# A change to a kernel

A Trainium2 kernel in raw Bass. Each change is traced through the code before it is run; then its result is given, and at the end why.

## The inputs

The reference program's inputs, by name, type and shape:

~~~text
r_gnn_feature: float32 [512, 128]
ids: int32 [512, 33]
tbl_0: float32 [12500, 128]
tbl_1: float32 [1000, 128]
tbl_2: float32 [1000, 128]
tbl_3: float32 [12500, 128]
tbl_4: float32 [1000, 128]
tbl_5: float32 [12500, 128]
tbl_6: float32 [1000, 128]
tbl_7: float32 [1000, 128]
tbl_8: float32 [1250, 128]
tbl_9: float32 [125000, 128]
tbl_10: float32 [1250, 128]
tbl_11: float32 [12500, 128]
tbl_12: float32 [1000, 128]
tbl_13: float32 [1000, 128]
tbl_14: float32 [1000, 128]
tbl_15: float32 [12500, 128]
tbl_16: float32 [12500, 128]
tbl_17: float32 [1000, 128]
tbl_18: float32 [1250, 128]
tbl_19: float32 [1000, 128]
tbl_20: float32 [1250, 128]
tbl_21: float32 [1250, 128]
tbl_22: float32 [1250, 128]
tbl_23: float32 [1250, 128]
tbl_24: float32 [1250, 128]
tbl_25: float32 [12500, 128]
tbl_26: float32 [12500, 128]
tbl_27: float32 [1250, 128]
tbl_28: float32 [1250, 128]
tbl_29: float32 [1250, 128]
tbl_30: float32 [1250, 128]
tbl_31: float32 [1250, 128]
tbl_32: float32 [1000, 128]
W_top1: float32 [384, 512]
b_top1: float32 [512]
W_top2: float32 [512, 256]
b_top2: float32 [256]
W_top3: float32 [256, 1]
L0_rec_attn_W: float32 [128, 128]
L0_rec_attn_b: float32 [128]
~~~

## The kernel

This version passes the check below. Lines that stand in the diff are not repeated here, as marked.

~~~python
from contextlib import ExitStack
import concourse.bass as bass
from concourse import mybir
F32 = mybir.dt.float32
I32 = mybir.dt.int32
ALU = mybir.AluOpType
ACT = mybir.ActivationFunctionType
AX = mybir.AxisListType
P = 128
FIELDS = 33
HOPS = FIELDS // 2
WIDE = FIELDS + HOPS
PAIRS = FIELDS * HOPS
HALF = PAIRS // 2
BATCH = 512
TILES = BATCH // P
QUADS = 4
STEPS = P // QUADS
BAND = FIELDS * WIDE
GROUP = 3
GPB = 3
ROWS = GROUP * GPB
POOLS = P // ROWS
LEFT = P - POOLS * ROWS
POOL_N = POOLS + 1
CHUNK = 4
CHUNKS = FIELDS // CHUNK + 1
BANKF = 512
# ... lines 29 to 35 stand in the diff
def flat(tensor_ap, offset, dims):
    return bass.AP(tensor=tensor_ap.tensor, offset=offset, ap=dims)
def build(nc, gnn, ids, tables, w_top1, b_top1, w_top2, b_top2, w_top3, attn_w, attn_b, out):
    fields_dram = nc.dram_tensor("fields_scratch", (BATCH * FIELDS, P), F32, kind="Internal").ap()
    band_dram = nc.dram_tensor("band_scratch", (P, BAND), F32, kind="Internal").ap()
    with ExitStack() as ctx:
        def sb(name, shape, dtype=F32):
            return ctx.enter_context(nc.sbuf_tensor(name, shape, dtype))
        def sem(name):
            return ctx.enter_context(nc.semaphore(name))
        idx = sb("idx", [P, TILES, FIELDS], I32)
        ring = sb("ring", [P, 2 * CHUNK, P])
        e_t = [sb(f"e_t{i}", [P, P, WIDE]) for i in range(2)]
        inner = sb("inner", [P, 2, QUADS, PAIRS])
        fm = sb("fm", [P, 2, QUADS, PAIRS])
        gnn_nat = sb("gnn_nat", [P, TILES, P])
        gnn_t = sb("gnn_t", [P, BATCH])
        attn_w_nat = sb("attn_w_nat", [P, P])
        attn_w_t = sb("attn_w_t", [P, P])
        ident = sb("ident", [P, P])
        gnn_diag = sb("gnn_diag", [P, STEPS, QUADS, 32])
        gnn_col = sb("gnn_col", [P, 2, QUADS, 32])
        neg_max = sb("neg_max", [P, 1])
        exp_sum = sb("exp_sum", [P, 1])
        inv_sum = sb("inv_sum", [P, 1])
        exps = sb("exps", [P, PAIRS])
        attn = sb("attn", [P, PAIRS])
        zeros = sb("zeros", [P, BAND])
# ... lines 64 to 76 stand in the diff
        x_ps = ctx.enter_context(nc.psum_tensor("x_ps", [P, 4, BANKF], F32))
        s_ps = ctx.enter_context(nc.psum_tensor("s_ps", [P, 2, BANKF], F32))
# ... lines 79 to 84 stand in the diff
        cleared = sem("cleared")
        bands_zeroed = sem("bands_zeroed")
        setup_turned = sem("setup_turned")
        setup_copied = sem("setup_copied")
        gathered = [sem(f"gathered{i}") for i in range(2)]
        stored = [sem(f"stored{i}") for i in range(2)]
        turned = sem("turned")
        turn_copied = sem("turn_copied")
        diag_ready = sem("diag_ready")
        inner_ready = sem("inner_ready")
        col_ready = sem("col_ready")
        x_ready = sem("x_ready")
        fm_ready = sem("fm_ready")
        scores_done = sem("scores_done")
        max_ready = sem("max_ready")
        exp_done = sem("exp_done")
        inv_ready = sem("inv_ready")
        attn_ready = sem("attn_ready")
        band_stored = sem("band_stored")
        pool_loaded = [sem(f"pool_loaded{i}") for i in range(2)]
        pool_done = sem("pool_done")
        pool_read = sem("pool_read")
        pool_summed = sem("pool_summed")
        mlp_done = sem("mlp_done")
# ... lines 109 to 114 stand in the diff
        pool_per_batch = 16 * (1 + GROUP)
        pool_per_tile = [pool_per_batch * (POOLS // 2) + 16 * (1 + LEFT), pool_per_batch * (POOLS // 2)]
        def gathered_by(t, c):
            if c == CHUNKS - 1:
                return gathered_per_tile[0] * (t + 1)
            return gathered_per_tile[c % 2] * t + 16 * CHUNK * (c // 2 + 1)
        block = ctx.enter_context(nc.Block())
        @block.sync
        def _(sp):
# ... lines 124 to 131 stand in the diff
                    flat(fields_dram, t * P * FIELDS * P + c * (CHUNK * P), [[FIELDS * P, P], [1, width * P]]),
                    ring[:, half * CHUNK:half * CHUNK + width, :].rearrange("p f d -> p (f d)"),
                ).then_inc(stored[half], 16)
            def store_tile(t):
                with sp.Fori(0, CHUNKS // 2) as i:
                    for half in range(2):
# ... lines 138 to 144 stand in the diff
                             flat(fields_dram, (t * P + row) * (FIELDS * P),
                                  [[P, GROUP * FIELDS], [GROUP * FIELDS * P, GPB], [1, P]])
                             ).then_inc(pool_loaded[slot], 16)
                for r in range(GROUP):
                    sp.dma_start(band[r * FIELDS:(r + 1) * FIELDS, slot, :, r, :],
                                 flat(band_dram, row * BAND + r * BAND,
# ... lines 151 to 174 stand in the diff
                             ).then_inc(pool_loaded[0], 16)
                for r in range(LEFT):
# ... lines 177 to 189 stand in the diff
        @block.gpsimd
        def _(pool):
            pool.memset(ident[:, :], 0.0).then_inc(ident_zero, 1)
            pool.wait_ge(ident_zero, 1)
            pool.affine_select(out=ident[:, :], in_=ident[:, :], compare_op=ALU.not_equal, fill=1.0, base=0,
                               pattern=[[-1, P]], channel_multiplier=1).then_inc(ident_ready, 1)
            pool.wait_ge(ids_loaded, 16)
# ... lines 197 to 203 stand in the diff
                    for j in range(min(CHUNK, FIELDS - CHUNK * c)):
                        field = CHUNK * c + j
                        pool.indirect_dma_start(
                            ring[:, half * CHUNK + j, :], None, tables[field],
                            bass.IndirectOffsetOnAxis(ap=idx[:, t, field:field + 1], axis=0),
                        ).then_inc(gathered[half], 16)
# ... lines 210 to 253 stand in the diff
                pe.matmul(m_ps[:, 0, 0:LEFT * WIDE], rows[0:LEFT * FIELDS, 0, 0, :],
                          band[0:LEFT * FIELDS, 0, 0, 0:LEFT, :].rearrange("p r w -> p (r w)"),
                          start=True, stop=True).then_inc(pool_done, 1)
            def mlp_layer1(t):
# ... lines 258 to 282 stand in the diff
            pe.transpose(m_ps[:, 0, 0:P], attn_w_nat[:, :], ident[:, :]).then_inc(setup_turned, 1)
            for t in range(TILES):
                mm = pe.transpose(m_ps[:, 1, t * P:(t + 1) * P], gnn_nat[:, t, :], ident[:, :])
# ... lines 286 to 292 stand in the diff
                if t > 0:
                    scores(base - 1, 1, stop=True)
                pair_products(base + 1, 1)
# ... lines 296 to 301 stand in the diff
                if t > 0:
                    for s in (POOL_AT, POOL_AT + 1):
                        pair_products(base + s, s % 2)
                        scores(base + s - 1, (s - 1) % 2)
# ... lines 306 to 425 stand in the diff
                dve.tensor_copy(gnn_col[:, slot, :, :],
                                flat(gnn_diag[:, :, :, :], m * (QUADS * 32), [[STEPS * QUADS * 32, P], [32, QUADS], [1, 32]])
                                ).then_inc(col_ready, 1)
            def copy_chunk(t, field, half, width, count, again):
                dve.wait_ge(turned, count)
                src = flat(m_ps[:, :, :], half * BANKF, [[2 * BANKF, P], [1, P], [P, width]])
                e = e_t[t % 2][:, :, :]
                cp = dve.tensor_copy(flat(e, field, [[P * WIDE, P], [WIDE, P], [1, width]]), src)
# ... lines 434 to 491 stand in the diff
                    normalise(t - 1)
# ... lines 493 to 534 stand in the diff
    import numpy as np
    import concourse.bacc as bacc
    from concourse.bass_utils import run_bass_kernel_spmd
    nc = bacc.Bacc("TRN2", target_bir_lowering=False, num_devices=1)
    arrays, ap = {}, {}
    for name in _INS:
        a = np.ascontiguousarray(inputs[name])
        arrays[f"in_{name}"] = a
        ap[name] = nc.dram_tensor(f"in_{name}", a.shape, mybir.dt.from_np(a.dtype), kind="ExternalInput").ap()
    out = nc.dram_tensor("out_y", (BATCH, 1), F32, kind="ExternalOutput").ap()
    build(nc, ap["r_gnn_feature"], ap["ids"], [ap[f"tbl_{f}"] for f in range(FIELDS)], ap["W_top1"], ap["b_top1"],
          ap["W_top2"], ap["b_top2"], ap["W_top3"], ap["L0_rec_attn_W"], ap["L0_rec_attn_b"], out)
    result = run_bass_kernel_spmd(nc, [arrays], core_ids=[0])
    return result.results[0]["out_y"]
~~~

## The check

Each version is built for the chip and then run in the instruction-level simulator with its race detector on. The run must end, and the outputs must be finite and agree with the reference within bounds. A version can fail by a data race, a semaphore race, a deadlock, NaN or inf, wrong values, a read of memory that it has not written, or a refusal by the build. The simulator fills memory that was never written with NaN and refuses most reads of bytes that still belong to an earlier tile.

## Change 1, to the kernel above

~~~diff
--- before.py
+++ after.py
@@ -29,7 +29,15 @@
 SCALE = 100.0
 POOL_AT = 4
 TRANS_AT = 20
-MLP_AT = 29
+MLP1_AT, MLP2_AT = 29, 31
+MLP3_AT = 1
+LAST = TILES - 1
+L_MLP1, L_MLP2, L_MLP3 = 21, 23, 24
+L_POOL_AT = 25
+STAGE_M = (0, 18, 28, STEPS)
+L_BATCHES = (0, 8, 12)
+TAIL_ROW = ROWS * L_BATCHES[2]
+TAIL_GROUPS = (P - TAIL_ROW) // GROUP
 LAG = 2
 H1, H2 = 512, 256
 K1, C1, C2 = 3, H1 // P, H2 // P
@@ -64,13 +72,17 @@
         rows = sb("rows", [GROUP * FIELDS, 2, GPB, P])
         band = sb("band", [GROUP * FIELDS, 2, GPB, GROUP, WIDE])
         pooled = sb("pooled", [P, ROWS * WIDE])
-        attn_out = sb("attn_out", [P, P])
+        tail_rows = sb("tail_rows", [GROUP * FIELDS, TAIL_GROUPS + 1, P])
+        tail_band = sb("tail_band", [GROUP * FIELDS, TAIL_GROUPS + 1, GROUP, WIDE])
+        attn_out = sb("attn_out", [P, 2, P])
         w1 = sb("w1", [P, K1, H1])
         w2 = sb("w2", [P, C1, H2])
         w3 = sb("w3", [P, C2])
         b1 = sb("b1", [P, C1])
         b2 = sb("b2", [P, C2])
         ab = sb("ab", [P, 1])
+        h1_gnn = sb("h1_gnn", [P, C1, BATCH])
+        h1_sum = sb("h1_sum", [P, C1, P])
         h1 = sb("h1", [P, C1, P])
         h2 = sb("h2", [P, C2, P])
         y = sb("y", [1, BATCH])
@@ -79,6 +91,7 @@
         m_ps = ctx.enter_context(nc.psum_tensor("m_ps", [P, 2, BANKF], F32))
         ids_loaded = sem("ids_loaded")
         gnn_loaded = sem("gnn_loaded")
+        biases_loaded = sem("biases_loaded")
         weights_loaded = sem("weights_loaded")
         ident_zero = sem("ident_zero")
         ident_ready = sem("ident_ready")
@@ -109,6 +122,11 @@
         h1_ready = sem("h1_ready")
         h2_ready = sem("h2_ready")
         y_ready = sem("y_ready")
+        gnn_layer_done = sem("gnn_layer_done")
+        gnn_layer_read = sem("gnn_layer_read")
+        h1_summed = sem("h1_summed")
+        tail_rows_loaded = sem("tail_rows_loaded")
+        tail_band_loaded = sem("tail_band_loaded")
         y_stored = sem("y_stored")
         gathered_per_tile = [16 * (FIELDS - CHUNK * (CHUNKS // 2)), 16 * CHUNK * (CHUNKS // 2)]
         stored_per_tile = [16 * (CHUNKS - CHUNKS // 2), 16 * (CHUNKS // 2)]
@@ -124,8 +142,6 @@
             sp.dma_start(idx[:, :, :], ids.rearrange("(t p) f -> p t f", p=P)).then_inc(ids_loaded, 16)
             sp.dma_start(attn_w_nat[:, :], attn_w).then_inc(gnn_loaded, 16)
             sp.dma_start(gnn_nat[:, :, :], gnn.rearrange("(t p) a -> p t a", p=P)).then_inc(gnn_loaded, 16)
-            sp.wait_ge(cleared, 1)
-            sp.dma_start(band_dram, zeros[:, :]).then_inc(bands_zeroed, 16)
             def store_chunk(t, c, half, width, count):
                 sp.wait_ge(gathered[half], count)
                 sp.dma_start(
@@ -138,7 +154,15 @@
                         store_chunk(t, 2 * i + half, half, CHUNK,
                                     gathered_per_tile[half] * t + 16 * CHUNK + 16 * CHUNK * i)
                 store_chunk(t, CHUNKS - 1, 0, 1, gathered_by(t, CHUNKS - 1))
-            def load_pool(t, k, slot, free_at, row):
+            def store_bands(stage, m0, m1):
+                sp.wait_ge(attn_ready, stage + 1)
+                for q in range(QUADS):
+                    sp.dma_start(flat(band_dram, (QUADS * m0 + q) * BAND + 1,
+                                      [[QUADS * BAND, m1 - m0], [WIDE + 1, FIELDS], [1, HOPS]]),
+                                 attn[32 * q + m0:32 * q + m1, :].rearrange("b (i k) -> b i k", k=HOPS)
+                                 ).then_inc(band_stored, 16)
+                sp.wait_ge(band_stored, 16 * QUADS * (stage + 1))
+            def load_pool(t, slot, free_at, row):
                 if free_at is not None:
                     sp.wait_ge(pool_done, free_at)
                 sp.dma_start(rows[:, slot, :, :],
@@ -151,24 +175,13 @@
                                       [[WIDE, FIELDS], [GROUP * BAND, GPB], [1, WIDE]])
                                  ).then_inc(pool_loaded[slot], 16)
             def pool_inputs(t):
-                if t == 0:
-                    sp.wait_ge(bands_zeroed, 16)
-                    sp.wait_ge(cleared, 3)
-                else:
-                    for slot in range(2):
-                        sp.wait_ge(pool_loaded[slot], pool_per_tile[slot] * t)
-                sp.wait_ge(attn_ready, t + 1)
-                sp.dma_start(flat(band_dram, 1, [[BAND, P], [WIDE + 1, FIELDS], [1, HOPS]]),
-                             attn[:, :].rearrange("b (i k) -> b i k", k=HOPS)).then_inc(band_stored, 16)
                 for half in range(2):
                     sp.wait_ge(stored[half], stored_per_tile[half] * (t + 1))
-                sp.wait_ge(band_stored, 16 * (t + 1))
                 for k in range(2):
-                    load_pool(t, k, k, POOL_N * t if t else None, ROWS * k)
+                    load_pool(t, k, POOL_N * t if t else None, ROWS * k)
                 with sp.Fori(1, POOLS // 2) as i:
                     for slot in range(2):
-                        load_pool(t, 2 * i + slot, slot, 2 * i + (POOL_N * t + slot - 1),
-                                  2 * ROWS * i + ROWS * slot)
+                        load_pool(t, slot, 2 * i + (POOL_N * t + slot - 1), 2 * ROWS * i + ROWS * slot)
                 sp.wait_ge(pool_done, POOL_N * t + POOLS - 1)
                 sp.dma_start(rows[0:LEFT * FIELDS, 0, 0, :],
                              flat(fields_dram, (t * P + POOLS * ROWS) * FIELDS * P, [[P, LEFT * FIELDS], [1, P]])
@@ -177,13 +190,37 @@
                     sp.dma_start(band[r * FIELDS:(r + 1) * FIELDS, 0, 0, r, :],
                                  flat(band_dram, (POOLS * ROWS + r) * BAND, [[WIDE, FIELDS], [1, WIDE]])
                                  ).then_inc(pool_loaded[0], 16)
+                for slot in range(2):
+                    sp.wait_ge(pool_loaded[slot], pool_per_tile[slot] * (t + 1))
             store_tile(0)
-            for t in range(TILES):
-                if t > 0:
-                    pool_inputs(t - 1)
-                if t + 1 < TILES:
-                    store_tile(t + 1)
-            pool_inputs(TILES - 1)
+            sp.wait_ge(cleared, 4)
+            sp.dma_start(band_dram, zeros[:, :]).then_inc(bands_zeroed, 16)
+            store_tile(1)
+            sp.wait_ge(bands_zeroed, 16)
+            for t in range(LAST):
+                store_bands(t, 0, STEPS)
+                pool_inputs(t)
+                if t + 2 < TILES:
+                    store_tile(t + 2)
+            for half in range(2):
+                sp.wait_ge(stored[half], stored_per_tile[half] * TILES)
+            first = (LAST * P + TAIL_ROW) * FIELDS * P
+            sp.dma_start(tail_rows[:, 0:TAIL_GROUPS, :],
+                         flat(fields_dram, first, [[P, GROUP * FIELDS], [GROUP * FIELDS * P, TAIL_GROUPS], [1, P]])
+                         ).then_inc(tail_rows_loaded, 16)
+            sp.dma_start(tail_rows[0:LEFT * FIELDS, TAIL_GROUPS, :],
+                         flat(fields_dram, first + TAIL_GROUPS * GROUP * FIELDS * P, [[P, LEFT * FIELDS], [1, P]])
+                         ).then_inc(tail_rows_loaded, 16)
+            for stage in range(2):
+                store_bands(LAST + stage, STAGE_M[stage], STAGE_M[stage + 1])
+                for k in range(L_BATCHES[stage], L_BATCHES[stage + 1]):
+                    load_pool(LAST, k % 2, POOL_N * LAST + max(k - 1, 0), ROWS * k)
+            store_bands(LAST + 2, STAGE_M[2], STAGE_M[3])
+            for r in range(GROUP):
+                groups = TAIL_GROUPS + (r < LEFT)
+                sp.dma_start(tail_band[r * FIELDS:(r + 1) * FIELDS, 0:groups, r, :],
+                             flat(band_dram, (TAIL_ROW + r) * BAND, [[WIDE, FIELDS], [GROUP * BAND, groups], [1, WIDE]])
+                             ).then_inc(tail_band_loaded, 16)
             sp.wait_ge(y_ready, TILES)
             sp.dma_start(out.rearrange("b o -> o b"), y[:, :]).then_inc(y_stored, 16)
             sp.wait_ge(y_stored, 16)
@@ -197,7 +234,7 @@
             for t in range(TILES):
                 for c in range(CHUNKS):
                     half = c % 2
-                    before = CHUNKS * t + (c - 2 if c >= 2 else c - 1 if c == 0 else c - 2)
+                    before = CHUNKS * t + (c - 1 if c == 0 else c - 2)
                     if before >= 0:
                         pool.wait_ge(turned, before + 1)
                         pool.wait_ge(stored[half], stored_per_tile[half] * t + 16 * (c // 2))
@@ -210,44 +247,47 @@
         @block.tensor
         def _(pe):
             def pair_products(n, slot, first=False):
-                pe.wait_ge(inner_ready, n + 1)
                 for q in range(QUADS):
-                    if not (first and q < 2):
-                        pe.wait_ge(fm_ready, QUADS * n + (q - 1))
+                    if first:
+                        pe.wait_ge(inner_ready, q + 1)
+                    elif q == 0:
+                        pe.wait_ge(inner_ready, QUADS * n + QUADS)
                     for h in range(2):
-                        mm = pe.matmul(x_ps[:, 2 * (q % 2) + h, 0:HALF], attn_w_t[:, :],
-                                       inner[:, slot, q, h * HALF:(h + 1) * HALF], start=True, stop=True)
-                    mm.then_inc(x_ready, 1)
+                        if not (first and q < 2):
+                            pe.wait_ge(fm_ready, 2 * QUADS * n + (2 * q + h - 3))
+                        pe.matmul(x_ps[:, 2 * (q % 2) + h, 0:HALF], attn_w_t[:, :],
+                                  inner[:, slot, q, h * HALF:(h + 1) * HALF], start=True, stop=True
+                                  ).then_inc(x_ready, 1)
             def scores(n, slot, start=False, stop=False):
-                pe.wait_ge(fm_ready, QUADS * n + QUADS)
+                pe.wait_ge(fm_ready, 2 * QUADS * n + 2 * QUADS)
                 pe.wait_ge(col_ready, n + 1)
                 for h in range(2):
                     for q in range(QUADS):
                         mm = pe.matmul(s_ps[32 * q:32 * q + 32, h, 0:HALF], gnn_col[:, slot, q, :],
                                        fm[:, slot, q, h * HALF:(h + 1) * HALF], start=start, stop=stop)
                 mm.then_inc(scores_done, 1)
-            def turn_chunk(t, c, half, width, count, copied):
+            def turn_chunk(half, width, count, copied):
                 pe.wait_ge(gathered[half], count)
                 if copied is not None:
                     pe.wait_ge(turn_copied, copied)
                 for j in range(width):
                     mm = pe.transpose(m_ps[:, half, j * P:(j + 1) * P], ring[:, half * CHUNK + j, :], ident[:, :])
                 mm.then_inc(turned, 1)
-            def pool_batch(loaded, slot):
+            def pool_batch(loaded, slot, read):
                 pe.wait_ge(pool_loaded[slot], loaded)
+                if read is not None:
+                    pe.wait_ge(pool_read, read)
                 for g in range(GPB):
                     mm = pe.matmul(m_ps[:, slot, g * GROUP * WIDE:(g + 1) * GROUP * WIDE], rows[:, slot, g, :],
                                    band[:, slot, g, :, :].rearrange("p r w -> p (r w)"), start=True, stop=True)
                 mm.then_inc(pool_done, 1)
             def pool_first(t, k):
-                if k == 0:
-                    pe.wait_ge(turn_copied, CHUNKS * min(t + 2, TILES))
-                    if t > 0:
+                if t > 0:
+                    if k == 0:
+                        pe.wait_ge(y_ready, t)
+                    else:
                         pe.wait_ge(h2_ready, C2 * t)
-                else:
-                    if t > 0:
-                        pe.wait_ge(y_ready, t)
-                pool_batch(pool_per_tile[k] * t + pool_per_batch, k)
+                pool_batch(pool_per_tile[k] * t + pool_per_batch, k, None)
             def pool_left(t):
                 pe.wait_ge(pool_loaded[0], pool_per_tile[0] * (t + 1))
                 pe.wait_ge(pool_read, POOL_N * t + POOLS - 1)
@@ -258,25 +298,21 @@
                 pe.wait_ge(pool_summed, POOL_N * (t + 1))
                 if t + 2 < TILES:
                     pe.wait_ge(turn_copied, CHUNKS * (t + 3) - 1)
-                g_cols = gnn_t[:, t * P:(t + 1) * P]
                 for c in range(C1):
-                    for n, (k, rhs) in enumerate(((0, g_cols), (2, g_cols), (1, attn_out[:, :]))):
-                        mm = pe.matmul(m_ps[:, 1, c * P:(c + 1) * P], w1[:, k, c * P:(c + 1) * P], rhs,
-                                       start=(n == 0), stop=(n == K1 - 1))
+                    mm = pe.matmul(m_ps[:, 1, c * P:(c + 1) * P], w1[:, 1, c * P:(c + 1) * P],
+                                   attn_out[:, t % 2, :], start=True, stop=True)
                 mm.then_inc(mlp_done, 1)
             def mlp_layer2(t):
-                pe.wait_ge(h1_ready, C1 * (t + 1))
-                if t + 2 < TILES:
-                    pe.wait_ge(turn_copied, CHUNKS * (t + 3))
+                pe.wait_ge(h1_ready, t + 1)
                 for c in range(C2):
                     for k in range(C1):
-                        mm = pe.matmul(m_ps[:, 0, c * P:(c + 1) * P], w2[:, k, c * P:(c + 1) * P], h1[:, k, :],
+                        mm = pe.matmul(m_ps[:, 1, c * P:(c + 1) * P], w2[:, k, c * P:(c + 1) * P], h1[:, k, :],
                                        start=(k == 0), stop=(k == C1 - 1))
                 mm.then_inc(mlp_done, 1)
             def mlp_layer3(t):
                 pe.wait_ge(h2_ready, C2 * (t + 1))
                 for k in range(C2):
-                    mm = pe.matmul(m_ps[0:1, 1, 0:P], w3[:, k:k + 1], h2[:, k, :], start=(k == 0), stop=(k == C2 - 1))
+                    mm = pe.matmul(m_ps[0:1, 0, 0:P], w3[:, k:k + 1], h2[:, k, :], start=(k == 0), stop=(k == C2 - 1))
                 mm.then_inc(mlp_done, 1)
             pe.wait_ge(ident_ready, 1)
             pe.wait_ge(gnn_loaded, 32)
@@ -286,7 +322,17 @@
             mm.then_inc(setup_turned, 1)
             pe.wait_ge(setup_copied, 2)
             for c in range(CHUNKS):
-                turn_chunk(0, c, c % 2, min(CHUNK, FIELDS - CHUNK * c), gathered_by(0, c), c - 1 if c >= 2 else None)
+                turn_chunk(c % 2, min(CHUNK, FIELDS - CHUNK * c), gathered_by(0, c), c - 1 if c >= 2 else None)
+                if c >= CHUNKS - 1 - C1 and c < CHUNKS - 1:
+                    part = c - (CHUNKS - 1 - C1)
+                    if part == 0:
+                        pe.wait_ge(weights_loaded, 16)
+                    for k in (0, 2):
+                        mm = pe.matmul(x_ps[:, part, :], w1[:, k, part * P:(part + 1) * P], gnn_t[:, :],
+                                       start=(k == 0), stop=(k == 2))
+                    mm.then_inc(gnn_layer_done, 1)
+            pe.wait_ge(gnn_layer_read, C1)
+            pe.wait_ge(weights_loaded, 48)
             for t in range(TILES):
                 base = STEPS * t
                 pair_products(base, 0, first=(t == 0))
@@ -296,6 +342,8 @@
                 if t > 0:
                     pe.wait_ge(exp_done, t)
                 scores(base, 0, start=True)
+                if t >= 2:
+                    mlp_layer3(t - 2)
                 for s in (2, 3):
                     pair_products(base + s, s % 2)
                     scores(base + s - 1, (s - 1) % 2)
@@ -306,120 +354,151 @@
                         pool_first(t - 1, s - POOL_AT)
                 with pe.Fori(1 if t > 0 else 0, POOLS // 2) as i:
                     for j in range(2):
-                        n = 2 * i + (base + POOL_AT + j)
-                        pair_products(n, j)
+                        pair_products(2 * i + (base + POOL_AT + j), j)
                         scores(2 * i + (base + POOL_AT + j - 1), 1 - j)
                         if t > 0:
-                            pe.wait_ge(pool_read, 2 * i + (POOL_N * (t - 1) + j - 1))
-                            pool_batch(pool_per_batch * i + (pool_per_tile[j] * (t - 1) + pool_per_batch), j)
+                            pool_batch(pool_per_batch * i + (pool_per_tile[j] * (t - 1) + pool_per_batch), j,
+                                       2 * i + (POOL_N * (t - 1) + j - 1))
+                if t == LAST:
+                    break
                 for s in (18, 19):
                     pair_products(base + s, s % 2)
                     scores(base + s - 1, (s - 1) % 2)
                     if t > 0 and s == 18:
                         pool_left(t - 1)
-                last = t + 1 == TILES
-                if not last:
-                    for s in (TRANS_AT, TRANS_AT + 1):
-                        pair_products(base + s, s % 2)
-                        scores(base + s - 1, (s - 1) % 2)
-                        c = s - TRANS_AT
-                        if t > 0:
-                            pe.wait_ge(pool_read, POOL_N * t)
-                        turn_chunk(t + 1, c, c, CHUNK, gathered_by(t + 1, c), CHUNKS * (t + 1))
-                with pe.Fori(0 if last else 1, CHUNKS // 2) as i:
+                for s in (TRANS_AT, TRANS_AT + 1):
+                    pair_products(base + s, s % 2)
+                    scores(base + s - 1, (s - 1) % 2)
+                    c = s - TRANS_AT
+                    if t > 0:
+                        pe.wait_ge(pool_read, POOL_N * t)
+                    turn_chunk(c, CHUNK, gathered_by(t + 1, c), CHUNKS * (t + 1))
+                with pe.Fori(1, CHUNKS // 2) as i:
                     for j in range(2):
                         pair_products(2 * i + (base + TRANS_AT + j), j)
                         scores(2 * i + (base + TRANS_AT + j - 1), 1 - j)
-                        if not last:
-                            turn_chunk(t + 1, None, j, CHUNK,
-                                       16 * CHUNK * i + (gathered_per_tile[j] * (t + 1) + 16 * CHUNK),
-                                       2 * i + (CHUNKS * (t + 1) + j - 1))
+                        turn_chunk(j, CHUNK, 16 * CHUNK * i + (gathered_per_tile[j] * (t + 1) + 16 * CHUNK),
+                                   2 * i + (CHUNKS * (t + 1) + j - 1))
                 for s in range(28, STEPS):
                     pair_products(base + s, s % 2)
                     scores(base + s - 1, (s - 1) % 2)
-                    if not last and s == 28:
-                        turn_chunk(t + 1, CHUNKS - 1, 0, 1, gathered_by(t + 1, CHUNKS - 1), CHUNKS * (t + 1) + 7)
-                    if t > 0 and s >= MLP_AT:
-                        (mlp_layer1, mlp_layer2, mlp_layer3)[s - MLP_AT](t - 1)
-            t = TILES - 1
+                    if s == 28:
+                        turn_chunk(0, 1, gathered_by(t + 1, CHUNKS - 1), CHUNKS * (t + 1) + 7)
+                    if t > 0 and s == MLP1_AT:
+                        mlp_layer1(t - 1)
+                    if t > 0 and s == MLP2_AT:
+                        mlp_layer2(t - 1)
+            base = STEPS * LAST
+            def own_pool(k):
+                if k < 2:
+                    pool_first(LAST, k)
+                else:
+                    pool_batch(pool_per_tile[k % 2] * LAST + pool_per_batch * (k // 2 + 1), k % 2,
+                               POOL_N * LAST + k - 1)
+            for s in range(POOL_AT + POOLS, STEPS):
+                pair_products(base + s, s % 2)
+                if s - 1 in STAGE_M:
+                    pe.wait_ge(exp_done, LAST + STAGE_M.index(s - 1))
+                scores(base + s - 1, (s - 1) % 2)
+                if s == POOL_AT + POOLS:
+                    pool_left(LAST - 1)
+                if s == L_MLP1:
+                    mlp_layer1(LAST - 1)
+                if s == L_MLP2:
+                    mlp_layer2(LAST - 1)
+                if s == L_MLP3:
+                    mlp_layer3(LAST - 1)
+                if s >= L_POOL_AT:
+                    own_pool(s - L_POOL_AT)
             scores(STEPS * TILES - 1, 1, stop=True)
-            pool_first(t, 0)
-            pool_first(t, 1)
-            with pe.Fori(1, POOLS // 2) as i:
-                for j in range(2):
-                    pe.wait_ge(pool_read, 2 * i + (POOL_N * t + j - 1))
-                    pool_batch(pool_per_batch * i + (pool_per_tile[j] * t + pool_per_batch), j)
-            pool_left(t)
-            mlp_layer1(t)
-            mlp_layer2(t)
-            mlp_layer3(t)
+            for k in range(STEPS - L_POOL_AT, L_BATCHES[2]):
+                own_pool(k)
+            pe.wait_ge(tail_rows_loaded, 32)
+            pe.wait_ge(tail_band_loaded, 16 * GROUP)
+            for g in range(TAIL_GROUPS + 1):
+                whole = g < TAIL_GROUPS
+                n_rows = GROUP if whole else LEFT
+                mm = pe.matmul(x_ps[:, g // GPB, (g % GPB) * GROUP * WIDE:((g % GPB) * GROUP + n_rows) * WIDE],
+                               tail_rows[0:n_rows * FIELDS, g, :],
+                               tail_band[0:n_rows * FIELDS, g, 0:n_rows, :].rearrange("p r w -> p (r w)"),
+                               start=True, stop=True)
+                if g % GPB == GPB - 1 or not whole:
+                    mm.then_inc(pool_done, 1)
+            mlp_layer1(LAST)
+            mlp_layer2(LAST)
+            mlp_layer3(LAST)
         @block.scalar
         def _(act):
-            act.dma_start(ab[:, :], attn_b.rearrange("(p o) -> p o", o=1)).then_inc(weights_loaded, 16)
+            act.dma_start(ab[:, :], attn_b.rearrange("(p o) -> p o", o=1)).then_inc(biases_loaded, 16)
+            act.dma_start(b1[:, :], b_top1.rearrange("(c p) -> p c", p=P),
+                          allow_slow_non_contiguous=True).then_inc(biases_loaded, 16)
+            act.dma_start(b2[:, :], b_top2.rearrange("(c p) -> p c", p=P),
+                          allow_slow_non_contiguous=True).then_inc(biases_loaded, 16)
+            act.wait_ge(turned, 2)
             act.dma_start(w1[:, :, :], w_top1.rearrange("(k p) n -> p k n", p=P)).then_inc(weights_loaded, 16)
+            act.wait_ge(turned, 5)
             act.dma_start(w2[:, :, :], w_top2.rearrange("(k p) n -> p k n", p=P)).then_inc(weights_loaded, 16)
             act.dma_start(w3[:, :], w_top3.rearrange("(k p) o -> p (k o)", p=P),
                           allow_slow_non_contiguous=True).then_inc(weights_loaded, 16)
-            act.dma_start(b1[:, :], b_top1.rearrange("(c p) -> p c", p=P),
-                          allow_slow_non_contiguous=True).then_inc(weights_loaded, 16)
-            act.dma_start(b2[:, :], b_top2.rearrange("(c p) -> p c", p=P),
-                          allow_slow_non_contiguous=True).then_inc(weights_loaded, 16)
-            def relus(n, slot, first=False, behind_first_row=None):
+            def relus(n, slot, first=False, stage=None):
                 for q in range(QUADS):
-                    act.wait_ge(x_ready, QUADS * n + (q + 1))
-                    if q == 0 and not first:
-                        act.wait_ge(scores_done, n - 1)
-                    act.activation(fm[:, slot, q, :].rearrange("p (h n) -> p h n", h=2),
-                                   x_ps[:, 2 * (q % 2):2 * (q % 2) + 2, 0:HALF],
-                                   ACT.Relu, bias=ab[:, 0:1]).then_inc(fm_ready, 1)
-                    if q == 0 and behind_first_row is not None:
-                        exp_rows(behind_first_row)
-            def exp_rows(t):
-                act.wait_ge(max_ready, t + 1)
-                if t > 0:
-                    act.wait_ge(attn_ready, t)
+                    for h in range(2):
+                        act.wait_ge(x_ready, 2 * QUADS * n + (2 * q + h + 1))
+                        if q == 0 and h == 0 and not first:
+                            act.wait_ge(scores_done, n - 1)
+                        act.activation(fm[:, slot, q, h * HALF:(h + 1) * HALF], x_ps[:, 2 * (q % 2) + h, 0:HALF],
+                                       ACT.Relu, bias=ab[:, 0:1]).then_inc(fm_ready, 1)
+                    if q == 0 and stage is not None:
+                        exp_rows(stage)
+            def exp_rows(stage):
+                act.wait_ge(max_ready, stage + 1)
+                if stage > 0:
+                    act.wait_ge(attn_ready, stage)
                 act.activation(exps[:, :].rearrange("p (h n) -> p h n", h=2), s_ps[:, :, 0:HALF], ACT.Exp,
                                bias=neg_max[:, 0:1], accum_out=exp_sum[:, 0:1]).then_inc(exp_done, 1)
-            def mlp_relu(t, layer, width, bank, bias, h, ready):
-                act.wait_ge(mlp_done, 3 * t + layer)
-                for c in range(width):
-                    act.activation(h[:, c, :], m_ps[:, bank, c * P:(c + 1) * P], ACT.Relu,
-                                   bias=bias[:, c:c + 1]).then_inc(ready, 1)
+            def mlp_relu2(t):
+                act.wait_ge(mlp_done, 3 * t + 2)
+                for c in range(C2):
+                    act.activation(h2[:, c, :], m_ps[:, 1, c * P:(c + 1) * P], ACT.Relu,
+                                   bias=b2[:, c:c + 1]).then_inc(h2_ready, 1)
             def mlp_out(t):
                 act.wait_ge(mlp_done, 3 * t + 3)
-                act.activation(y[0:1, t * P:(t + 1) * P], m_ps[0:1, 1, 0:P], ACT.Copy).then_inc(y_ready, 1)
-            act.wait_ge(weights_loaded, 16 * 6)
+                act.activation(y[0:1, t * P:(t + 1) * P], m_ps[0:1, 0, 0:P], ACT.Copy).then_inc(y_ready, 1)
+            act.wait_ge(biases_loaded, 48)
+            for c in range(C1):
+                act.wait_ge(gnn_layer_done, c + 1)
+                act.activation(h1_gnn[:, c, :], x_ps[:, c, :], ACT.Identity,
+                               bias=b1[:, c:c + 1]).then_inc(gnn_layer_read, 1)
             for t in range(TILES):
                 base = STEPS * t
                 relus(base, 0, first=(t == 0))
-                relus(base + 1, 1, first=(t == 0), behind_first_row=t - 1 if t > 0 else None)
-                with act.Fori(1, 14) as i:
+                relus(base + 1, 1, first=(t == 0), stage=t - 1 if t > 0 else None)
+                if t >= 2:
+                    mlp_out(t - 2)
+                with act.Fori(1, 9 if t == LAST else 14) as i:
                     for j in range(2):
                         relus(2 * i + (base + j), j)
-                for s in range(28, STEPS):
-                    relus(base + s, s % 2)
-                    if t > 0 and s == MLP_AT:
-                        mlp_relu(t - 1, 1, C1, 1, b1, h1, h1_ready)
-                    if t > 0 and s == MLP_AT + 1:
-                        mlp_relu(t - 1, 2, C2, 0, b2, h2, h2_ready)
-                    if t > 0 and s == MLP_AT + 2:
+                for s in range(18 if t == LAST else 28, STEPS):
+                    relus(base + s, s % 2,
+                          stage=LAST + STAGE_M.index(s - 1) - 1 if t == LAST and s - 1 in STAGE_M else None)
+                    if t > 0 and s == (L_MLP2 if t == LAST else MLP2_AT):
+                        mlp_relu2(t - 1)
+                    if t == LAST and s == L_MLP3:
                         mlp_out(t - 1)
-            t = TILES - 1
-            exp_rows(t)
-            mlp_relu(t, 1, C1, 1, b1, h1, h1_ready)
-            mlp_relu(t, 2, C2, 0, b2, h2, h2_ready)
-            mlp_out(t)
+            exp_rows(LAST + 2)
+            mlp_relu2(LAST)
+            mlp_out(LAST)
         @block.vector
         def _(dve):
             def product(n, slot, t, m, first=False):
                 if not first:
-                    dve.wait_ge(x_ready, QUADS * n - QUADS)
+                    dve.wait_ge(x_ready, 2 * QUADS * n - 2 * QUADS)
                 e = e_t[t % 2][:, :, :]
                 dve.tensor_tensor(
                     inner[:, slot, :, :].rearrange("p q (i k) -> p q i k", k=HOPS),
-                    flat(e, m * WIDE, [[P * WIDE, P], [32 * WIDE, QUADS], [1, FIELDS], [0, HOPS]]),
-                    flat(e, m * WIDE + 1, [[P * WIDE, P], [32 * WIDE, QUADS], [1, FIELDS], [1, HOPS]]),
-                    ALU.mult).then_inc(inner_ready, 1)
+                    flat(e, m * (QUADS * WIDE), [[P * WIDE, P], [WIDE, QUADS], [1, FIELDS], [0, HOPS]]),
+                    flat(e, m * (QUADS * WIDE) + 1, [[P * WIDE, P], [WIDE, QUADS], [1, FIELDS], [1, HOPS]]),
+                    ALU.mult).then_inc(inner_ready, QUADS)
             def column(n, slot, m, first=False):
                 if not first:
                     dve.wait_ge(scores_done, n - 1)
@@ -434,58 +513,75 @@
                 if again:
                     cp = dve.tensor_copy(flat(e, field + FIELDS, [[P * WIDE, P], [WIDE, P], [1, width]]), src)
                 cp.then_inc(turn_copied, 1)
-            def pool_sum(t, count, slot, row, n_rows):
+            def pool_sum(t, count, bank, row, n_rows):
                 dve.wait_ge(pool_done, count)
-                dve.tensor_tensor(pooled[:, 0:n_rows * WIDE], m_ps[:, slot, 0:n_rows * WIDE],
+                dve.tensor_tensor(pooled[:, 0:n_rows * WIDE], bank[:, 0:n_rows * WIDE],
                                   flat(e_t[t % 2][:, :, :], row * WIDE, [[P * WIDE, P], [1, n_rows * WIDE]]),
                                   ALU.mult).then_inc(pool_read, 1)
                 dve.wait_ge(pool_read, count)
-                dve.tensor_reduce(flat(attn_out[:, :], row, [[P, P], [1, n_rows]]),
+                dve.tensor_reduce(flat(attn_out[:, :, :], (t % 2) * P + row, [[2 * P, P], [1, n_rows]]),
                                   pooled[:, 0:n_rows * WIDE].rearrange("p (r w) -> p r w", w=WIDE),
                                   AX.X, ALU.add).then_inc(pool_summed, 1)
                 dve.wait_ge(pool_summed, count)
-            def row_max(t):
-                dve.wait_ge(scores_done, STEPS * (t + 1))
-                if t > 0:
-                    dve.wait_ge(exp_done, t)
+            def own_pool_sum(k):
+                pool_sum(LAST, POOL_N * LAST + k + 1, m_ps[:, k % 2, :], ROWS * k, ROWS)
+            def row_max(stage, steps):
+                dve.wait_ge(scores_done, steps)
+                if stage > 0:
+                    dve.wait_ge(exp_done, stage)
                 dve.tensor_reduce(neg_max[:, 0:1], s_ps[:, :, 0:HALF], AX.XY, ALU.max,
                                   negate=True).then_inc(max_ready, 1)
-            def normalise(t):
-                dve.wait_ge(exp_done, t + 1)
+            def normalise(stage):
+                dve.wait_ge(exp_done, stage + 1)
                 dve.reciprocal(inv_sum[:, :], exp_sum[:, :]).then_inc(inv_ready, 1)
-                dve.wait_ge(inv_ready, t + 1)
-                if t > 0:
-                    dve.wait_ge(band_stored, 16 * t)
+                dve.wait_ge(inv_ready, stage + 1)
+                if stage > 0:
+                    dve.wait_ge(band_stored, 16 * QUADS * stage)
                 dve.tensor_scalar(attn[:, :], exps[:, :], inv_sum[:, 0:1], SCALE, ALU.mult,
                                   ALU.mult).then_inc(attn_ready, 1)
-            dve.memset(zeros[:, :], 0.0).then_inc(cleared, 1)
-            dve.memset(gnn_diag[:, :, :, :], 0.0).then_inc(cleared, 1)
-            dve.memset(band[:, :, :, :, :], 0.0).then_inc(cleared, 1)
+            def mlp_relu1(t):
+                dve.wait_ge(mlp_done, 3 * t + 1)
+                dve.tensor_tensor(h1_sum[:, :, :], m_ps[:, 1, :].rearrange("p (c b) -> p c b", c=C1),
+                                  h1_gnn[:, :, t * P:(t + 1) * P], ALU.add).then_inc(h1_summed, 1)
+                dve.wait_ge(h1_summed, t + 1)
+                dve.tensor_scalar(h1[:, :, :], h1_sum[:, :, :], 0.0, None, ALU.max).then_inc(h1_ready, 1)
             dve.wait_ge(setup_turned, 1)
             dve.tensor_copy(attn_w_t[:, :], m_ps[:, 0, 0:P]).then_inc(setup_copied, 1)
             dve.wait_ge(setup_turned, 2)
             dve.tensor_copy(gnn_t[:, :], m_ps[:, 1, :]).then_inc(setup_copied, 1)
+            dve.memset(gnn_diag[:, :, :, :], 0.0).then_inc(cleared, 1)
+            dve.memset(band[:, :, :, :, :], 0.0).then_inc(cleared, 1)
+            dve.memset(tail_band[:, :, :, :], 0.0).then_inc(cleared, 1)
+            dve.memset(zeros[:, :], 0.0).then_inc(cleared, 1)
             for c in range(CHUNKS):
                 copy_chunk(0, CHUNK * c, c % 2, min(CHUNK, FIELDS - CHUNK * c), c + 1, c < HOPS // CHUNK)
+            dve.wait_ge(gnn_layer_read, C1)
             for t in range(TILES):
                 base = STEPS * t
+                dve.wait_ge(turn_copied, CHUNKS * (t + 1))
                 if t == 0:
+                    e = e_t[0][:, :, :]
+                    for q in range(QUADS):
+                        dve.tensor_tensor(
+                            inner[:, 0, q, :].rearrange("p (i k) -> p i k", k=HOPS),
+                            flat(e, q * WIDE, [[P * WIDE, P], [1, FIELDS], [0, HOPS]]),
+                            flat(e, q * WIDE + 1, [[P * WIDE, P], [1, FIELDS], [1, HOPS]]),
+                            ALU.mult).then_inc(inner_ready, 1)
                     dve.wait_ge(setup_copied, 2)
-                    dve.wait_ge(cleared, 2)
+                    dve.wait_ge(cleared, 1)
                 else:
+                    product(base, 0, t, 0)
                     dve.wait_ge(col_ready, base)
                 dve.tensor_copy(flat(gnn_diag[:, :, :, :], 0,
                                      [[STEPS * QUADS * 32, P], [32, QUADS], [QUADS * 32 + 1, STEPS]]),
-                                gnn_t[:, t * P:(t + 1) * P].rearrange("a (q m) -> a q m", q=QUADS)
+                                gnn_t[:, t * P:(t + 1) * P].rearrange("a (m q) -> a q m", q=QUADS)
                                 ).then_inc(diag_ready, 1)
-                dve.wait_ge(turn_copied, CHUNKS * (t + 1))
-                product(base, 0, t, 0, first=(t == 0))
                 dve.wait_ge(diag_ready, t + 1)
                 column(base, 0, 0, first=(t == 0))
                 product(base + 1, 1, t, 1, first=(t == 0))
                 column(base + 1, 1, 1, first=(t == 0))
                 if t > 0:
-                    row_max(t - 1)
+                    row_max(t - 1, STEPS * t)
                 product(base + 2, 0, t, 2)
                 column(base + 2, 0, 2)
                 if t > 0:
@@ -493,42 +589,63 @@
                 for s in (3, 4, 5):
                     product(base + s, s % 2, t, s)
                     column(base + s, s % 2, s)
-                if t > 1:
-                    dve.wait_ge(mlp_done, 3 * (t - 2) + 1)
+                if t > 2:
+                    dve.wait_ge(mlp_done, 3 * (t - 3) + 1)
                 with dve.Fori(0, POOLS // 2) as i:
                     for j in range(2):
                         s0 = POOL_AT + LAG + j
                         product(2 * i + (base + s0), j, t, 2 * i + s0)
                         column(2 * i + (base + s0), j, 2 * i + s0)
                         if t > 0:
-                            pool_sum(t - 1, 2 * i + (POOL_N * (t - 1) + j + 1), j, 2 * ROWS * i + ROWS * j, ROWS)
+                            pool_sum(t - 1, 2 * i + (POOL_N * (t - 1) + j + 1), m_ps[:, j, :],
+                                     2 * ROWS * i + ROWS * j, ROWS)
+                if t == LAST:
+                    break
                 for s in (20, 21):
                     product(base + s, s % 2, t, s)
                     column(base + s, s % 2, s)
                     if t > 0 and s == 20:
-                        pool_sum(t - 1, POOL_N * t, 0, POOLS * ROWS, LEFT)
+                        pool_sum(t - 1, POOL_N * t, m_ps[:, 0, :], POOLS * ROWS, LEFT)
                 for first_chunk, last_chunk in ((0, HOPS // CHUNK), (HOPS // CHUNK, CHUNKS - 1)):
                     with dve.Fori(first_chunk // 2, last_chunk // 2) as i:
                         for j in range(2):
                             s0 = TRANS_AT + LAG + j
                             product(2 * i + (base + s0), j, t, 2 * i + s0)
                             column(2 * i + (base + s0), j, 2 * i + s0)
-                            if t + 1 < TILES:
-                                copy_chunk(t + 1, 2 * CHUNK * i + CHUNK * j, j, CHUNK,
-                                           2 * i + (CHUNKS * (t + 1) + j + 1), first_chunk == 0)
+                            copy_chunk(t + 1, 2 * CHUNK * i + CHUNK * j, j, CHUNK,
+                                       2 * i + (CHUNKS * (t + 1) + j + 1), first_chunk == 0)
                 for s in (30, 31):
                     product(base + s, s % 2, t, s)
                     column(base + s, s % 2, s)
-                    if t + 1 < TILES and s == 30:
+                    if s == 30:
                         copy_chunk(t + 1, FIELDS - 1, 0, 1, CHUNKS * (t + 2), False)
-            t = TILES - 1
-            row_max(t)
-            normalise(t)
-            dve.wait_ge(mlp_done, 3 * (t - 1) + 1)
-            with dve.Fori(0, POOLS // 2) as i:
-                for j in range(2):
-                    pool_sum(t, 2 * i + (POOL_N * t + j + 1), j, 2 * ROWS * i + ROWS * j, ROWS)
-            pool_sum(t, POOL_N * (t + 1), 0, POOLS * ROWS, LEFT)
+                    if t > 0 and s == MLP1_AT + LAG:
+                        mlp_relu1(t - 1)
+            base = STEPS * LAST
+            for s in range(20, STEPS):
+                if s - LAG in STAGE_M:
+                    row_max(LAST + STAGE_M.index(s - LAG) - 1, base + s - LAG)
+                product(base + s, s % 2, LAST, s)
+                column(base + s, s % 2, s)
+                if s - LAG in STAGE_M:
+                    normalise(LAST + STAGE_M.index(s - LAG) - 1)
+                if s == 20:
+                    pool_sum(LAST - 1, POOL_N * LAST, m_ps[:, 0, :], POOLS * ROWS, LEFT)
+                if s == L_MLP1 + LAG:
+                    mlp_relu1(LAST - 1)
+                    dve.wait_ge(mlp_done, 3 * (LAST - 2) + 1)
+                if s >= L_POOL_AT + LAG:
+                    own_pool_sum(s - LAG - L_POOL_AT)
+            own_pool_sum(STEPS - LAG - L_POOL_AT)
+            row_max(LAST + 2, STEPS * TILES)
+            own_pool_sum(STEPS - LAG - L_POOL_AT + 1)
+            normalise(LAST + 2)
+            for k in range(STEPS - L_POOL_AT, L_BATCHES[2]):
+                own_pool_sum(k)
+            for k in range(L_BATCHES[2], POOL_N):
+                pool_sum(LAST, POOL_N * LAST + k + 1, x_ps[:, k - L_BATCHES[2], :], ROWS * k,
+                         ROWS if k < POOLS else LEFT)
+            mlp_relu1(LAST)
 _INS = (["r_gnn_feature", "ids"] + [f"tbl_{f}" for f in range(FIELDS)]
         + ["W_top1", "b_top1", "W_top2", "b_top2", "W_top3", "L0_rec_attn_W", "L0_rec_attn_b"])
 def kernel(**inputs):
~~~

### Trace

1. The diff in order.
 - Constants: `STAGE_M=(0,18,28,32)`, `L_BATCHES=(0,8,12)`, so `TAIL_ROW`=108 and `TAIL_GROUPS`=6.
 - SBUF: adds `tail_rows`, `tail_band`, `h1_gnn`, `h1_sum`; doubles `attn_out`.
 - Semaphores: adds `biases_loaded`, `gnn_layer_*`, `h1_summed`, `tail_*_loaded`.
 - SP: `store_bands` in four DMAs per stage, moved band zeroing, end waits in `pool_inputs`, tail loads.
 - Pool: `before` rewritten.
 - PE: `x_ready`/`fm_ready` per half, gnn part of layer 1 in `x_ps` during tile 0, layers moved, last tile staged.
 - ACT: biases and weights on separate semaphores, w1 gated on `turned` 2, w2/w3 on `turned` 5, half-width relus.
 - DVE: row map m*4+q, `inner_ready` +4, memset order, `mlp_relu1`, staged softmax, tail sums from `x_ps`.

2. Space. Growth is 3584+4116+512+8192+2048 = 18452 bytes. The printed buffers total about 165 KB per partition, well below the limit. PSUM stays at 4+2+2 banks.

3. Row map. `product` reads e at (4m+q)*49, and `gnn_t` is viewed as "(m q) -> q m". `store_bands` sends partition 32q+m to row 4m+q, with start `(QUADS*m0+q)*BAND+1` and step 4*BAND. Consistent. Stage 0 completes 72 rows = 8 batches; stage 1 completes 112 rows, which covers 12 batches (108 rows).

4. `x_ps` reuse. Half h of quad q writes bank 2(q%2)+h. Its earlier reader is relu index 8n+2q+h-4, so the count needed is 8n+2q+h-3, exactly the `fm_ready` wait. For n=0, q<2 no wait applies, and `pe.wait_ge(gnn_layer_read, C1)` covers the gnn reads.

5. `inner_ready`. The n=0 products give 4 increments of 1; n=1 adds 4, making 8, and PE waits for 4*1+4=8. Later steps likewise. The Trainium skill's overview lists compute semaphores as incrementing by 1. Whether the builder refuses +4 is not shown, so it remains a small risk.

6. Pool gate. For c=0, t=1: `before`=8, waits `turned` 9. c=1 gives `before`=9-1=8 as well, the same as the old expression. No change.

7. m_ps. `mlp_layer3(t-2)` writes bank 0 at the head of tile t. Chunk 8 was read there by DVE, whose `product(base)` follows `dve.wait_ge(turn_copied, CHUNKS*(t+1))`; PE has already waited for that product. `pool_first` then waits `y_ready` for bank 0 and `h2_ready` for bank 1. Layer 1 of tile 0, at s=29 of tile 1, waits `turn_copied` 9*3-1=26, all bank 1 chunks. Layer 2 reuses bank 1 only after `h1_ready`, behind DVE's read. Ordered.

8. `attn_out`. Slot 0 is reused by tile 2 after `mlp_done` 1, slot 1 by tile 3 after `mlp_done` 4. These are layer1(0) and layer1(1). Correct.

9. Staged softmax: could it deadlock at s=19/20 of the last tile? DVE `row_max(3)` needs `scores_done` base+18, which PE gives at s=18. ACT runs quad 0 of step 19, then `exp_rows(3)`; PE holds `scores(18)` on `exp_done` 4. DVE `column(20)` needs scores(18), issued after `exp_done` 4, which depends on the earlier row_max, on `attn_ready` 3 and on quad 0 of step 19. No cycle. Unfinished rows hold zero scores, so exp gives 1 and stays finite. At 28, `exp_done` 5 behaves the same way. `normalise(4)` needs `band_stored` 256, the four stages before it.

10. Last-tile pooling. Load 7 waits `pool_done` 45+6; PE issues own_pool(5) at s=30 behind `pool_read` 49, which DVE gives with sum 3 at s=30. `store_bands(4)` comes after load 7, and `normalise(5)` after it; no cycle. Tail matmuls g=0..6 use banks 0,0,0,1,1,1,2 and increment `pool_done` three times, matching k=12,13,14. `tail_band` is zeroed before SP's `cleared` 4. Group 6 uses 66 partitions, loaded for r=0,1.

11. Weight loads. ACT issues w1 with `then_inc(weights_loaded, 16)` after `turned` 2. It then runs `act.wait_ge(turned, 5)` and issues w2 and w3 on the same `weights_loaded`. PE does `turn_chunk` for c=4, whose last transpose raises `turned` to 5. Only after that, with part = 4-(9-1-4) = 0, does it run `pe.wait_ge(weights_loaded, 16)`.

12. Does any line keep w2 from being issued before w1 has landed? `turned` 5 comes from chunk 4, which waits only on `gathered` and `turn_copied`. Neither depends on w1, and ACT itself has no wait on `weights_loaded` between the DMAs. So w1, w2 and w3 can all be in flight when PE waits for 16. The sum 16 can be made of, say, 12 parts from w1 and 4 from w2 or w3.

13. Does the shared ACT queue close it? The Trainium skill's DMA page says completion is not FIFO per issuing engine and that two DMAs in flight sharing one semaphore let an early threshold pass before the first has landed. HWDGE may also write 16-k at once for a small k. So no. The final `weights_loaded` 48 is a full total and is sound, but comes after the gnn matmuls have read w1.

14. Compare the other shared counters. `gathered` chunks of one half are separated by `turned` and `stored`; `pool_loaded` batches by `pool_done`, plus the new end waits at the tile boundary; `band_stored` is awaited in full by SP after each stage; `biases_loaded` is awaited only at 48. `cleared` 1 on DVE comes from in-order instructions of one engine. Only the wait for 16 on `weights_loaded` is an intermediate threshold with later increments ordered neither after it nor after the increment it counts.

15. Weighing. The rest of the large change traces clean, with +4 increments and a mid-group PSUM read as lesser unknowns. The ungated w2/w3 increments can meet PE's wait for w1 during tile 0, before the later stages. The same gap leaves the w1 read unordered, but the ambiguous wait is met first. The forecast is a semaphore race on `weights_loaded`.

Verdict before the run: it fails with a semaphore race (chance of passing: 18 in 100).

### Result

The version failed with a semaphore race.

~~~text
SemaphoreRace: Activation (I-3859) increments semaphore 103:weights_loaded from 16 to 32 and is not ordered after PE (I-1044)'s wait for it >= 16, which can be met by Activation (I-3857) (incremented it to 16) and also by this update: on hardware the wait may pass after either.
~~~

## Trying a fix

Steps 11 to 13 found it. Activation's I-3857 is w1's load, raising `weights_loaded` to 16; I-3859, raising it to 32, is w2's, unordered against PE I-1044's wait for 16. A counter of w1's own supplies the distinction and adds no wait on ACT.

~~~diff
--- before.py
+++ after.py
@@ -93,4 +93,5 @@
         gnn_loaded = sem("gnn_loaded")
         biases_loaded = sem("biases_loaded")
+        w1_loaded = sem("w1_loaded")
         weights_loaded = sem("weights_loaded")
         ident_zero = sem("ident_zero")
@@ -327,5 +328,5 @@
                     part = c - (CHUNKS - 1 - C1)
                     if part == 0:
-                        pe.wait_ge(weights_loaded, 16)
+                        pe.wait_ge(w1_loaded, 16)
                     for k in (0, 2):
                         mm = pe.matmul(x_ps[:, part, :], w1[:, k, part * P:(part + 1) * P], gnn_t[:, :],
@@ -333,5 +334,5 @@
                     mm.then_inc(gnn_layer_done, 1)
             pe.wait_ge(gnn_layer_read, C1)
-            pe.wait_ge(weights_loaded, 48)
+            pe.wait_ge(weights_loaded, 32)
             for t in range(TILES):
                 base = STEPS * t
@@ -436,5 +437,5 @@
                           allow_slow_non_contiguous=True).then_inc(biases_loaded, 16)
             act.wait_ge(turned, 2)
-            act.dma_start(w1[:, :, :], w_top1.rearrange("(k p) n -> p k n", p=P)).then_inc(weights_loaded, 16)
+            act.dma_start(w1[:, :, :], w_top1.rearrange("(k p) n -> p k n", p=P)).then_inc(w1_loaded, 16)
             act.wait_ge(turned, 5)
             act.dma_start(w2[:, :, :], w_top2.rearrange("(k p) n -> p k n", p=P)).then_inc(weights_loaded, 16)
~~~

Only w1 increments `w1_loaded`, so 16 is its full total; w2 and w3 total 32 on `weights_loaded`, the count PE now awaits. No wait is added, so no new deadlock cycle appears. One more semaphore should fit. The other shared counters trace as full totals or ordered reuse. The remaining risk is a fault the early stop hid, mainly in the staged last tile. Chance of passing: 82 in 100.

The patched version stopped with an error in the simulator.

~~~text
RuntimeError: Attempt to read from psum tensor s_ps but that data is in the middle of an accumulation group. 
~~~

### A second try, on top of the first

The race report is gone; it had hidden a second fault, the mid-group read that step 15 left as a lesser unknown. On the last tile, `row_max(LAST, base + 18)` and then `exp_rows(LAST)` read `s_ps` after step 17, and stage `LAST + 1` does so after step 27. The last-tile loop's `scores` calls pass no `stop`; only the final call for `STEPS * TILES - 1` does, so the group is open at both early reads. The change's staged softmax set this off. Each stage needs a closed group: stop at steps 17 and 27, start at 18 and 28. Restarting is sound because `exp_done` already holds those steps behind the reads, rows from `m0` on still hold zeros, and `store_bands` sends only `m0` to `m1`.

~~~diff
--- before.py
+++ after.py
@@ -401,5 +401,5 @@
                 if s - 1 in STAGE_M:
                     pe.wait_ge(exp_done, LAST + STAGE_M.index(s - 1))
-                scores(base + s - 1, (s - 1) % 2)
+                scores(base + s - 1, (s - 1) % 2, start=s - 1 in STAGE_M, stop=s in STAGE_M)
                 if s == POOL_AT + POOLS:
                     pool_left(LAST - 1)
~~~

At `s` 18 and 28 the calls close steps 17 and 27; at 19 and 29 they open steps 18 and 28, so every `s_ps` read meets a closed group. Restarting zeroes rows already read into `exps`, whose exp stays finite and is not sent again. Each start covers the same eight bank and quadrant regions as at a tile's head. No semaphore count changes. The last tile's pooling and tail remain unexercised, which is the main risk. Chance of passing: 85 in 100.

The patched version passed the check.

The pass confirms that both reports are cured together, with no wait added; the patched version was not run on a chip. Separating w1 was tested by the second run, where the race was gone. The `start` and `stop` flags went in together, so the pass does not show whether the stop alone would do.

## Why change 1 failed

Two DMAs in flight may share a semaphore only under a wait for their full total, because completion is not FIFO per issuing engine, as step 13 found. Before the change the printed wait on the six weight loads was that total, `act.wait_ge(weights_loaded, 16 * 6)`.

The second rule is the simulator's: for matmuls issued as these are, PSUM data may be read only after its accumulation group has been closed. Before the change `row_max` and `exp_rows` read `s_ps` only after all 32 steps of a tile, when `stop=True` had closed the group. The Trainium skill's PSUM page says that hardware allows a synchronised read of a partial sum, so that refusal alone does not show harm on a chip. The flags of the second try answer the simulator's rule; the separate counter is the part that removes a fault a chip could meet.

A chip can be harmed by the first fault: partial completions of w1 and a later load can sum to 16, and PE can then multiply w1 bytes that have not landed.

The trace in hindsight. The forecast was right about the failure reported first. Steps 11 to 13 decided it and hold: part 0 falls at chunk 9-1-4 = 4, and `turned` 5 lets w2 be in flight at PE's wait for 16. The failing version reached the race detector, so the build did not refuse step 5's `inner_ready` +4.

Step 9 traced the order of the staged softmax and its finite values, but did not ask whether the group on `s_ps` was closed at each read. Step 15 named the mid-group read and ranked it as a lesser unknown; the second run showed it to be a refusal by itself, so its claim that the rest of the change traces clean was wrong. The patched version's pass fits step 14's reading of the other counters, but does not prove it. No deciding step rested on left-out lines.

To carry over. When a change adds a wait for part of a DMA semaphore's total, check that every later DMA on that semaphore is issued only after that wait has passed or after the increments it counts have all arrived; a wait on another progress counter between the issues helps only if that counter is itself raised after one of these. When a change reads an accumulator earlier than before, check also that its group is closed at that read, because the simulator refuses a read of an open one.
